# Tensor-engine prologue of the pipelined attention/recurrence phase: filler matmuls and a new order for the first tiles' work

A Trainium2 kernel in raw Bass, reviewed for correctness before it was run.

## The reference

~~~python
import numpy as np
import jax
import jax.numpy as jnp
def _softmax(x, axis=-1):
    return jax.nn.softmax(x, axis=axis)
def _gelu(x):
    return jax.nn.gelu(x, approximate=True)
def _silu(x):
    return jax.nn.silu(x)
def _sigmoid(x):
    return jax.nn.sigmoid(x)
def _layernorm(x, axis=-1, eps=1e-05):
    m = jnp.mean(x, axis=axis, keepdims=True)
    v = jnp.var(x, axis=axis, keepdims=True)
    return (x - m) / jnp.sqrt(v + eps)
def _scatter_add(tgt, idx, src, axis=0):
    return tgt.at[idx].add(src)
def _segment_sum(src, seg, n):
    return jax.ops.segment_sum(src, seg, n)
kernel_name = 'mk_adaln_attn_ffn_d1_seqx_r8_d73c9f'
def setup_inputs(seed: int=0):
    np.random.seed(seed)
    _w = jnp.asarray
    def _rec_inputs():
        import jax
        import jax.numpy as jnp
        _rk = jax.random.key(seed)
        x = -7.109e-05 + 0.9999 * jax.random.normal(jax.random.fold_in(_rk, 1), (32, 128, 128), jnp.float32)
        _lenS = 128 - jax.random.randint(jax.random.fold_in(_rk, 7), (32,), 0, max(1, 128 // 4) + 1, jnp.int32)
        _lenS2 = 128 - jax.random.randint(jax.random.fold_in(_rk, 8), (32,), 0, max(1, 128 // 4) + 1, jnp.int32)
        cond_1024 = 0.00782532 + 1.00527 * jax.random.normal(jax.random.fold_in(_rk, 11), (32, 128), jnp.float32)
        return (x, cond_1024)
    x, cond_1024 = _rec_inputs()
    def _L0_cond_setup():
        import jax, jax.numpy as jnp
        import numpy as np
        B, S, T = (8, 1024, 1)
        SRC_DIM = 128
        TGT_DIM = 128
        NUM_HEADS = 16
        key = jax.random.key(seed)
        ks = jax.random.split(key, 12)
        sc_in = 1.0 / np.sqrt(SRC_DIM)
        sc_tg = 1.0 / np.sqrt(TGT_DIM)
        return {'query': jax.random.normal(ks[0], (B, S, SRC_DIM), dtype=jnp.float32), 'target': jax.random.normal(ks[1], (B, T, TGT_DIM), dtype=jnp.float32), 'Wq': jax.random.normal(ks[2], (SRC_DIM, TGT_DIM), dtype=jnp.float32) * sc_in, 'bq': jax.random.normal(ks[3], (TGT_DIM,), dtype=jnp.float32) * 0.01, 'Wk': jax.random.normal(ks[4], (TGT_DIM, TGT_DIM), dtype=jnp.float32) * sc_tg, 'bk': jax.random.normal(ks[5], (TGT_DIM,), dtype=jnp.float32) * 0.01, 'Wv': jax.random.normal(ks[6], (TGT_DIM, TGT_DIM), dtype=jnp.float32) * sc_tg, 'bv': jax.random.normal(ks[7], (TGT_DIM,), dtype=jnp.float32) * 0.01, 'Wo': jax.random.normal(ks[8], (TGT_DIM, SRC_DIM), dtype=jnp.float32) * sc_tg, 'bo': jax.random.normal(ks[9], (SRC_DIM,), dtype=jnp.float32) * 0.01, 'num_heads': NUM_HEADS}
    _L0_cond_all = _L0_cond_setup()
    _L0_cond_in = {k: v for k, v in _L0_cond_all.items() if k in ('Wq', 'bq', 'Wk', 'bk', 'Wv', 'bv', 'Wo', 'bo')}
    del _L0_cond_all
    def _L0_attn_setup():
        import jax, jax.numpy as jnp
        import numpy as np
        DIM = 128
        HEADS = 16
        EPS = 1e-06
        key = jax.random.key(seed)
        ks = jax.random.split(key, 6)
        b, t = (2, 128)
        s = 1.0 / np.sqrt(DIM)
        return {'x': jax.random.normal(ks[0], (b, t, DIM), dtype=jnp.float32), 'Wq': jax.random.normal(ks[1], (DIM, DIM), dtype=jnp.float32) * s, 'Wk': jax.random.normal(ks[2], (DIM, DIM), dtype=jnp.float32) * s, 'Wv': jax.random.normal(ks[3], (DIM, DIM), dtype=jnp.float32) * s, 'Wo': jax.random.normal(ks[4], (DIM, DIM), dtype=jnp.float32) * s, 'bo': jax.random.normal(ks[5], (DIM,), dtype=jnp.float32) * 0.01}
    _L0_attn_all = _L0_attn_setup()
    _L0_attn_in = {k: v for k, v in _L0_attn_all.items() if k in ('Wq', 'Wk', 'Wv', 'Wo', 'bo')}
    del _L0_attn_all
    def _L0_cond2_setup():
        import jax, jax.numpy as jnp
        import numpy as np
        INPUT_DIM = 128
        LATENT_DIM = 128
        key = jax.random.key(seed)
        ks = jax.random.split(key, 8)
        B, T = (64, 64)
        concat_dim = INPUT_DIM + LATENT_DIM
        s = lambda fan_in: 1.0 / np.sqrt(fan_in)
        return {'x': jax.random.normal(ks[0], (B, T, INPUT_DIM), dtype=jnp.float32), 'h0': jax.random.normal(ks[1], (B, LATENT_DIM), dtype=jnp.float32), 'w_W': jax.random.uniform(ks[2], (concat_dim, 2 * LATENT_DIM), jnp.float32, -s(concat_dim), s(concat_dim)), 'w_b': jax.random.uniform(ks[3], (2 * LATENT_DIM,), jnp.float32, -s(concat_dim), s(concat_dim)), 'wx_W': jax.random.uniform(ks[4], (INPUT_DIM, LATENT_DIM), jnp.float32, -s(INPUT_DIM), s(INPUT_DIM)), 'wx_b': jax.random.uniform(ks[5], (LATENT_DIM,), jnp.float32, -s(INPUT_DIM), s(INPUT_DIM)), 'wh_W': jax.random.uniform(ks[6], (LATENT_DIM, LATENT_DIM), jnp.float32, -s(LATENT_DIM), s(LATENT_DIM)), 'wh_b': jax.random.uniform(ks[7], (LATENT_DIM,), jnp.float32, -s(LATENT_DIM), s(LATENT_DIM))}
    _L0_cond2_all = _L0_cond2_setup()
    _L0_cond2_in = {k: v for k, v in _L0_cond2_all.items() if k in ('w_W', 'w_b', 'wx_W', 'wx_b', 'wh_W', 'wh_b')}
    del _L0_cond2_all
    def _L0_ffn_setup():
        import jax, jax.numpy as jnp
        import numpy as np
        B, T, C = (4, 256, 128)
        NUM_EXPERTS = 8
        TOP_K = 2
        D_EXPERT = 4 * C * TOP_K // NUM_EXPERTS
        key = jax.random.key(seed)
        k0, k1, k2, k3 = jax.random.split(key, 4)
        x = jax.random.normal(k0, (B, T, C), dtype=jnp.float32)
        router_w = jax.random.normal(k1, (NUM_EXPERTS, C), dtype=jnp.float32) * 0.02
        w1_all = jax.random.normal(k2, (NUM_EXPERTS, C, D_EXPERT), dtype=jnp.float32) * 0.02
        w2_all = jax.random.normal(k3, (NUM_EXPERTS, D_EXPERT, C), dtype=jnp.float32) * 0.02
        return {'x': x, 'router_w': router_w, 'w1_all': w1_all, 'w2_all': w2_all}
    _L0_ffn_all = _L0_ffn_setup()
    _L0_ffn_in = {k: v for k, v in _L0_ffn_all.items() if k in ('router_w', 'w1_all', 'w2_all')}
    del _L0_ffn_all
    return {'x': x, 'cond_1024': cond_1024, 'L0_cond_Wq': _L0_cond_in['Wq'], 'L0_cond_bq': _L0_cond_in['bq'], 'L0_cond_Wk': _L0_cond_in['Wk'], 'L0_cond_bk': _L0_cond_in['bk'], 'L0_cond_Wv': _L0_cond_in['Wv'], 'L0_cond_bv': _L0_cond_in['bv'], 'L0_cond_Wo': _L0_cond_in['Wo'], 'L0_cond_bo': _L0_cond_in['bo'], 'L0_attn_Wq': _L0_attn_in['Wq'], 'L0_attn_Wk': _L0_attn_in['Wk'], 'L0_attn_Wv': _L0_attn_in['Wv'], 'L0_attn_Wo': _L0_attn_in['Wo'], 'L0_attn_bo': _L0_attn_in['bo'], 'L0_cond2_w_W': _L0_cond2_in['w_W'], 'L0_cond2_w_b': _L0_cond2_in['w_b'], 'L0_cond2_wx_W': _L0_cond2_in['wx_W'], 'L0_cond2_wx_b': _L0_cond2_in['wx_b'], 'L0_cond2_wh_W': _L0_cond2_in['wh_W'], 'L0_cond2_wh_b': _L0_cond2_in['wh_b'], 'L0_ffn_router_w': _L0_ffn_in['router_w'], 'L0_ffn_w1_all': _L0_ffn_in['w1_all'], 'L0_ffn_w2_all': _L0_ffn_in['w2_all']}
def reference(x, cond_1024, L0_cond_Wq, L0_cond_bq, L0_cond_Wk, L0_cond_bk, L0_cond_Wv, L0_cond_bv, L0_cond_Wo, L0_cond_bo, L0_attn_Wq, L0_attn_Wk, L0_attn_Wv, L0_attn_Wo, L0_attn_bo, L0_cond2_w_W, L0_cond2_w_b, L0_cond2_wx_W, L0_cond2_wx_b, L0_cond2_wh_W, L0_cond2_wh_b, L0_ffn_router_w, L0_ffn_w1_all, L0_ffn_w2_all):
    import jax
    import jax.numpy as jnp
    def _L0_cond_ref(query, target, Wq, bq, Wk, bk, Wv, bv, Wo, bo, num_heads):
        import jax, jax.numpy as jnp
        import numpy as np
        B, S, T = (8, 1024, 1)
        SRC_DIM = 128
        TGT_DIM = 128
        NUM_HEADS = 16
        b, s, _ = query.shape
        H = num_heads
        hd = Wq.shape[1] // H
        def shard(t):
            return t.reshape(b, -1, H, hd).transpose(0, 2, 1, 3)
        q = shard(query @ Wq + bq).reshape(b, H * s, hd)
        k = shard(target @ Wk + bk).reshape(b, H, hd).transpose(0, 2, 1)
        v = shard(target @ Wv + bv).reshape(b, H, hd)
        scores = jnp.einsum('bnd,bdh->bnh', q, k) / jnp.sqrt(jnp.asarray(hd, q.dtype))
        scores = jax.nn.softmax(scores, axis=-1)
        context = jnp.einsum('bnh,bhd->bnd', scores, v)
        context = context.transpose(0, 2, 1).reshape(b, s, H * hd)
        return context @ Wo + bo
    def _L0_attn_ref(x, Wq, Wk, Wv, Wo, bo):
        import jax, jax.numpy as jnp
        import numpy as np
        DIM = 128
        HEADS = 16
        EPS = 1e-06
        b, t, e = x.shape
        h = HEADS
        d = e // h
        q = x @ Wq
        k = x @ Wk
        v = x @ Wv
        mh = lambda z: z.reshape(b, t, h, d).transpose(0, 2, 1, 3)
        q, k, v = (mh(q), mh(k), mh(v))
        q = jax.nn.softmax(q, axis=-1)
        k = jax.nn.elu(k) + 1.0
        k_cumsum = jnp.cumsum(k, axis=1)[..., None]
        context = jnp.einsum('bhnd,bhne->bhnde', k, v)
        context = jnp.cumsum(context, axis=1)
        context = context / (k_cumsum + EPS)
        attn = jnp.einsum('bhnd,bhnde->bhne', q, context)
        attn = attn.transpose(0, 2, 1, 3).reshape(b, t, e)
        return attn @ Wo + bo
    def _L0_cond2_ref(x, h0, w_W, w_b, wx_W, wx_b, wh_W, wh_b):
        import jax, jax.numpy as jnp
        import numpy as np
        INPUT_DIM = 128
        LATENT_DIM = 128
        xT = jnp.swapaxes(x, 0, 1)
        def step(h, x_t):
            fused = jax.nn.sigmoid(jnp.concatenate([x_t, h], axis=-1) @ w_W + w_b)
            hidden_state, output_state = jnp.split(fused, 2, axis=-1)
            memory_state = x_t @ wx_W + wx_b + hidden_state * (h @ wh_W + wh_b)
            h_new = output_state * h + (1.0 - output_state) * jnp.tanh(memory_state)
            return (h_new, h_new)
        _, hs = jax.lax.scan(step, h0, xT)
        return jnp.swapaxes(hs, 0, 1)
    def _L0_ffn_ref(x, router_w, w1_all, w2_all):
        import jax, jax.numpy as jnp
        import numpy as np
        B, T, C = (4, 256, 128)
        NUM_EXPERTS = 8
        TOP_K = 2
        D_EXPERT = 4 * C * TOP_K // NUM_EXPERTS
        b, t, c = x.shape
        x_flat = x.reshape(-1, c)
        router_logits = x_flat @ router_w.T
        top_k_logits, top_k_idx = jax.lax.top_k(router_logits, TOP_K)
        router_probs = jax.nn.softmax(top_k_logits, axis=-1)
        hidden = jnp.einsum('nc,ecd->ned', x_flat, w1_all)
        hidden = jnp.square(jax.nn.relu(hidden))
        out_all = jnp.einsum('ned,edc->nec', hidden, w2_all)
        sel = jnp.take_along_axis(out_all, top_k_idx[:, :, None], axis=1)
        out = jnp.sum(sel * router_probs[:, :, None], axis=1)
        return out.reshape(b, t, c)
    x = x + _L0_attn_ref(_L0_cond_ref(x, cond_1024[:, None, :], L0_cond_Wq, L0_cond_bq, L0_cond_Wk, L0_cond_bk, L0_cond_Wv, L0_cond_bv, L0_cond_Wo, L0_cond_bo, 16), L0_attn_Wq, L0_attn_Wk, L0_attn_Wv, L0_attn_Wo, L0_attn_bo)
    x = x + _L0_ffn_ref(_L0_cond2_ref(x, cond_1024, L0_cond2_w_W, L0_cond2_w_b, L0_cond2_wx_W, L0_cond2_wx_b, L0_cond2_wh_W, L0_cond2_wh_b), L0_ffn_router_w, L0_ffn_w1_all, L0_ffn_w2_all)
    return x
_drawn_inputs = setup_inputs
def setup_inputs(seed=0):
    import zlib
    import numpy as np
    out = dict(_drawn_inputs(seed))
    spreads = {}
    factors = {'L0_cond_bq': 8.0,
     'L0_cond_bk': 8.0,
     'L0_cond_bv': 8.0,
     'L0_cond_bo': 8.0,
     'L0_attn_Wq': 7.764,
     'L0_attn_Wk': 3.754,
     'L0_attn_bo': 4.872,
     'L0_cond2_w_W': 8.0,
     'L0_cond2_w_b': 8.0,
     'L0_cond2_wx_W': 8.0,
     'L0_cond2_wx_b': 8.0,
     'L0_cond2_wh_W': 8.0,
     'L0_cond2_wh_b': 8.0,
     'L0_ffn_router_w': 8.0,
     'L0_ffn_w1_all': 8.0,
     'L0_ffn_w2_all': 8.0}
    for name, (base, spread) in spreads.items():
        noise = np.random.default_rng([zlib.crc32(name.encode()), seed]).standard_normal(out[name].shape)
        drawn = base * np.exp(spread * noise) if base else spread * noise
        out[name] = jnp.asarray(drawn.astype(out[name].dtype))
    for name, factor in factors.items():
        out[name] = (out[name] * factor).astype(out[name].dtype)
    return out
~~~

## The kernel before

This version passed the check below.

Parts that the change does not touch are left out, as marked.

~~~python
from contextlib import ExitStack
import concourse.bass as bass
from concourse import mybir
F32 = mybir.dt.float32
BF16 = mybir.dt.bfloat16
ALU = mybir.AluOpType
ACT = mybir.ActivationFunctionType
AX = mybir.AxisListType
B, S, C = 32, 128, 128
H, D = 16, 8
NE, DE = 8, 128
P = 128
STEPS = 4
TILES = S // STEPS
TOK = STEPS * B
GROUP = 4
EARLY = 4
PAIRS = B // 2
BODY = 4
LEAD = 4
PEEL = 4
UNROLL = 4
EPS = 1e-6
NONE = -3.0e38
SCALE = float(D) ** -0.5
# ... lines 26 to 40 left out
def adaln_attention_recurrence_moe(nc, x, cond, cWq, cbq, cWk, cbk, cWv, cbv, cWo, cbo, aWq, aWk, aWv, aWo, abo,
                                   w_W, w_b, wx_W, wx_b, wh_W, wh_b, router_w, w1_all, w2_all, out):
    with ExitStack() as ctx:
        def sb(name, shape, dt=F32):
            return ctx.enter_context(nc.sbuf_tensor(name, shape, dt))
        def sem(name):
            return ctx.enter_context(nc.semaphore(name))
        bank = [ctx.enter_context(nc.psum_tensor(f"bank{i}", [P, 512], F32)) for i in range(8)]
        Z, DV, MEM, TR, QKV, ATT, HID, OUT = bank
# ... lines 50 to 56 left out
        wxw, whw_raw, whw = sb("wxw", [P, P]), sb("whw_raw", [P, P]), sb("whw", [P, P])
        w1 = sb("w1", [P, NE, DE])
        w2 = sb("w2", [P, NE, C])
        rout_raw, routT = sb("rout_raw", [NE, P]), sb("routT", [P, NE])
# ... lines 61 to 82 left out
        XT = sb("XT", [P, B, S])
        CTX = sb("CTX", [P, S, B])
# ... lines 85 to 151 left out
        KV = [(cond_raw[:, :], cond), (cwk[:, :], cWk), (brow_kv[0:1, :], row(cbk)), (cwv[:, :], cWv),
              (brow_kv[1:2, :], row(cbv))]
        Q = [(cwq[:, :], cWq), (brow_q[:, :], row(cbq))]
        LATE = [
# ... lines 156 to 160 left out
            (rout_raw[:, :], router_w),
            (w1[:, :, :], w1_all.rearrange("e c d -> c e d")), (w2[:, :, :], w2_all.rearrange("e d c -> d e c"))]
        LATE_ALL = 16 * len(LATE)
        block = ctx.enter_context(nc.Block())
# ... lines 165 to 172 left out
        def hidden_bank(t, half):
            return (QKV, ATT)[half] if is_last(t) else HID
        def out_bank(t):
            return Z if is_last(t) else OUT
# ... lines 177 to 208 left out
        def _(pool):
# ... lines 210 to 214 left out
            def band(t, lo, hi, pattern, mult):
                link(pool.affine_select(out=t, in_=t, compare_op=ALU.is_ge, fill=0.0, base=-lo,
                                        pattern=pattern, channel_multiplier=mult))
                link(pool.affine_select(out=t, in_=t, compare_op=ALU.is_ge, fill=0.0, base=hi,
                                        pattern=[[-s, k] for s, k in pattern], channel_multiplier=-mult))
            link(pool.memset(ident[:, :], 1.0))
# ... lines 221 to 235 left out
            link(pool.memset(pairs[:, :, :], 1.0))
            link(pool.affine_select(out=pairs[:, :, 0], in_=pairs[:, :, 0], compare_op=ALU.is_ge, fill=0.0, base=2,
                                    pattern=[[0, TOK]], channel_multiplier=-1))
            pool.memset(top[:, NE:], NONE)
# ... lines 240 to 285 left out
            def weigh(t, p, half):
                a, b = half * D // 2, (half + 1) * D // 2
                pool.wait_ge(kv_sum, 4 * t + 2 + 2 * half)
                if half == 0:
                    pool.wait_ge(qn_done, t + 1)
                    at_least(pool, a_red, 2 * t)
                pool.tensor_tensor(
                    qc[:, a:b, :, :], kvs[:, a * D:b * D, :].rearrange("p (d e) h -> p d e h", d=D // 2),
                    qn[:, p, a:b, :].unsqueeze(2).broadcast_to([P, D // 2, D, H]), ALU.mult).then_inc(qc_done, 1)
            def add_halves(t):
                pool.wait_ge(qc_done, 2 * t + 2)
                pool.tensor_tensor(qc[:, 0:D // 2, :, :], qc[:, 0:D // 2, :, :], qc[:, D // 2:, :, :], ALU.add)\
                    .then_inc(qh_done, 1)
            def ramp():
                keys(0, 0)
                outer(0, 0, 0)
            def iteration(t, p, has):
                q = 1 - p
                if has(0):
                    outer(t, p, 1)
                if has(1):
                    keys(t + 1, q)
                if has(0):
                    queries(t, p)
                    weigh(t, p, 0)
                    weigh(t, p, 1)
                    add_halves(t)
                if has(1):
                    outer(t + 1, q, 0)
            def finale():
                pass
            pipeline(pool, ramp, iteration, finale)
        @block.tensor
        def _(pe):
            def mm(dst, w, rhs, start=True):
                return pe.matmul(dst, w, rhs, start=start, stop=True, skip_group_check=True)
            def x_T(g, half, it):
                pe.wait_ge(x_in[half], 16 * it + 16)
                at_least(pe, xT_sb, g)
                for j in range(GROUP):
                    last = pe.transpose(bank[6][:, j * P:(j + 1) * P], xin[:, half, j, :], ident[:, :])
                last.then_inc(xT_ps, 1)
            def q_of(g):
                pe.wait_ge(xT_sb, g + 1)
                at_least(pe, q_sb, g)
                mm(bank[7][:, :], cwq[:, :], XT[:, ds(GROUP * g, GROUP), :].rearrange("p b s -> p (b s)"))\
                    .then_inc(q_ps, 1)
            pe.wait_ge(ident_ok, 1)
            pe.wait_ge(w_kv, 16 * len(KV))
            pe.transpose(bank[0][:, 0:B], cond_raw[:, :], ident[0:B, 0:B])
            pe.transpose(bank[0][:, B:B + 2], brow_kv[:, :], ident[0:2, 0:2]).then_inc(ct_ps, 1)
            pe.wait_ge(ct_sb, 2)
            mm(bank[1][:, 0:B], cwk[:, :], condT[:, :])
            mm(bank[1][:, B:2 * B], cwv[:, :], condT[:, :]).then_inc(kv_ps, 1)
            x_T(0, 0, 0)
            pe.wait_ge(w_q, 16 * len(Q))
            pe.transpose(bank[0][:, 0:1], brow_q[:, :], ident[0:1, 0:1]).then_inc(bq_ps, 1)
            pe.wait_ge(consts, 1)
            pe.wait_ge(kvm, 1)
            mm(keys_early, rep_d[:, :], kmask[:, :, 0:EARLY]).then_inc(kr_ps, 1)
            q_of(0)
            pe.wait_ge(kvm, 2)
            mm(bank[3][:, 0:D * B], rep_h[:, :], vmask[:, :, :].rearrange("p d b -> p (d b)")).then_inc(vr_ps, 1)
            def scores(u, k, g):
                if k % 2 == 0:
                    pe.wait_ge(q_sb, g + 1)
                if isinstance(u, int) and u == 0:
                    pe.wait_ge(kbd0_ok, 2)
                    pe.wait_ge(bq_sb, 1)
                else:
                    pe.wait_ge(kbd_ok, 2 * u)
                at_least(pe, s_sub, u - 1)
                for i in range(2):
                    j = 2 * (k % 2) + i
                    last = mm(bank[k % 2][:, i * H * H:(i + 1) * H * H], qT[:, k // 2, j * P:(j + 1) * P],
                              kbd[:, j, :, :].rearrange("p h g -> p (h g)"))
                last.then_inc(s_ps, 1)
            def probs_T(u, k):
                pe.wait_ge(s_exp, u + 1)
                at_least(pe, pT_sb, u - 1)
                for j in range(4):
                    last = pe.transpose(bank[2 + k % 2][:, j * P:(j + 1) * P], sexp[:, k % 2, j * P:(j + 1) * P],
                                        ident[:, :])
                last.then_inc(pT_ps, 1)
            def context(u, k):
                pe.wait_ge(pT_sb, u + 1)
                at_least(pe, c_sb, u - 1)
                pe.wait_ge(vbd_ok, u + 1)
                for i in range(2):
                    dst = bank[4 + k % 2][:, i * 144:(i + 1) * 144].rearrange("p (d j l) -> p d j l", d=D + 1, j=2)
                    for j in range(2):
                        last = mm(dst[:, :, j, :], pT[:, k % 2, (2 * i + j) * P:(2 * i + j + 1) * P],
                                  vbd[:, ds(2 * u + i, 1), :, :].rearrange("p o d h -> p (o d) h"))
                last.then_inc(c_ps, 1)
            def first(it, start, end):
                for k in range(BODY):
                    u = BODY * it + k
                    ahead = k % 2 == 0 and not (end and k)
                    if not (end and k == BODY - 1):
                        scores(u + 1, (k + 1) % BODY, 2 * it + (k + 1) // 2)
                    if ahead:
                        q_of(2 * it + k // 2 + 1)
                    probs_T(u, k)
                    if not (start and k == 0):
                        context(u - 1, (k - 1) % BODY)
                    if k % 2 and not end:
                        x_T(2 * it + 2 + k // 2, k // 2, it + 1)
            pe.wait_ge(kr_sb, 1)
            scores(0, 0, 0)
            pe.wait_ge(kvm, 3)
            x_T(1, 1, 0)
            mm(keys_late, rep_d[:, :], kmask[:, :, EARLY:]).then_inc(kr_ps, 1)
            first(0, True, False)
            with pe.Fori(1, PAIRS // BODY - 1) as it:
                first(it, False, False)
            first(PAIRS // BODY - 1, False, True)
            pe.wait_ge(w_late, LATE_ALL)
            pe.wait_ge(xT_sb, B // GROUP)
            pe.transpose(bank[6][:, 0:NE], rout_raw[:, :], ident[0:NE, 0:NE])
            pe.transpose(bank[6][:, NE:NE + 2], brow_o[:, :], ident[0:2, 0:2]).then_inc(rt_ps, 1)
            context(PAIRS - 1, BODY - 1)
            pe.wait_ge(consts, 2)
            pe.wait_ge(aw_ok, 3)
            pe.wait_ge(rt_sb, 2)
            pe.wait_ge(c_sb, PAIRS)
            def h_of(p):
                return h2[:, p, :, :, 1].rearrange("p l b -> p (l b)")
            def y(t):
                at_least(pe, qkv_sb, t)
                mm(QKV[:, 0:P], cwo[:, :], CTXf[:, ds(TOK * t, TOK)]).then_inc(y_ps, 1)
            def qkv_of(t):
                pe.wait_ge(y_sb, t + 1)
                mm(QKV[:, P:], yT[:, :], aw[:, :, :].rearrange("p w n -> p (w n)")).then_inc(qkv_ps, 1)
            def att_T(t):
                pe.wait_ge(a_red, 2 * t + 2)
                at_least(pe, x1_done, t)
                at_least(pe, x1t_sb, t)
                pe.transpose(ATT[:, 0:P], att[:, :, :].rearrange("p h e -> p (h e)"), ident[:, :]).then_inc(aT_ps, 1)
            def project_out(t):
                pe.wait_ge(aT_sb, t + 1)
                mm(ATT[:, P:2 * P], awo[:, :], attT[:, :]).then_inc(p_ps, 1)
            def x_rows(t, p):
                pe.wait_ge(x1_done, t + 1)
                pe.transpose(ATT[:, 2 * P:3 * P], x1T[:, p, :, :].rearrange("p l b -> p (l b)"), ident[:, :])\
                    .then_inc(x1t_ps, 1)
            def gates_x(t, p):
                xs = x1T[:, p, :, :].rearrange("p l b -> p (l b)")
                if isinstance(t, int) and t == 0:
                    pe.wait_ge(gb_in, 16 * 9)
                    pe.wait_ge(h_init, 2)
                pe.wait_ge(x1_done, t + 1)
                at_least(pe, ga_done, STEPS * t)
                mm(Z[:, 0:TOK], zbias[:, 0:P], ones[:, :])
                mm(Z[:, TOK:2 * TOK], zbias[:, P:2 * P], ones[:, :], start=False)
                mm(Z[:, 0:TOK], gwx[:, 0:P], xs, start=False)
                mm(Z[:, TOK:2 * TOK], gwx[:, P:2 * P], xs, start=False)
            def memory_x(t, p):
                xs = x1T[:, p, :, :].rearrange("p l b -> p (l b)")
                odd = MEM[:, 1:2 * TOK:2]
                at_least(pe, m_done, STEPS * t)
                mm(MEM[:, 0:2 * TOK], mbias[:, :], pairs[:, :, :].rearrange("p n i -> p (n i)"))
                mm(odd, wxw[:, :], xs, start=False).then_inc(xz_done, 1)
            def logits(t, p):
                pe.wait_ge(h_done, STEPS * t + STEPS)
                at_least(pe, hsq_sb, 2 * t - 1)
                mm(TR[:, 0:NE], h_of(p), routT[:, :]).then_inc(l_ps, 1)
            def hidden(t, p, half):
                pe.wait_ge(h_done, STEPS * t + STEPS)
                if not is_last(t):
                    at_least(pe, hid_sb, 2 * t + half)
                mm(hidden_bank(t, half)[:, :], h_of(p), w1[:, 4 * half:4 * half + 4, :].rearrange("p e d -> p (e d)"))\
                    .then_inc(hid_ps, 1)
            def hidden_T(t, half):
                pe.wait_ge(hid_sb, 2 * t + half + 1)
                at_least(pe, hsq_sb, 2 * t + half)
                if half and not is_last(t):
                    pe.wait_ge(l_out, t + 2)
                for j in range(4):
                    last = pe.transpose(TR[:, j * P:(j + 1) * P], hid[:, half, j, :], ident[:, :])
                last.then_inc(hT_ps, 1)
            def experts_out(t, half):
                pe.wait_ge(hsq_sb, 2 * t + half + 1)
                if half == 0 and not is_last(t):
                    at_least(pe, res_done, NE * t)
                for j in range(4):
                    last = mm(out_bank(t)[:, 0:C], hsq[:, half, j * P:(j + 1) * P], w2[:, 4 * half + j, :],
                              start=half == 0 and j == 0)
                last.then_inc(o_ps, 1)
            def h_before(p, s):
                return h2[:, p, s - 1, :, 1] if s else h2[:, 1 - p, STEPS - 1, :, 1]
            def step_gates(t, p, s):
                at_least(pe, h_done, STEPS * t + s)
                h = h_before(p, s)
                col = s * B
                mm(Z[:, col:col + B], gwh[:, 0:P], h, start=False)
                mm(Z[:, TOK + col:TOK + col + B], gwh[:, P:2 * P], h, start=False).then_inc(z_ps, 1)
            def step_memory(t, p, s):
                h = h_before(p, s)
                mm(MEM[:, 2 * s * B:2 * (s + 1) * B], whw[:, :], h.unsqueeze(2).broadcast_to([P, B, 2]),
                   start=False).then_inc(g_ps, 1)
            def ramp():
                y(0)
                qkv_of(0)
                y(1)
                qkv_of(1)
                y(2)
                qkv_of(2)
                att_T(0)
                project_out(0)
                x_rows(0, 0)
                y(3)
                qkv_of(3)
            def iteration(t, p, has):
                q = 1 - p
                if has(4):
                    y(t + 4)
                if has(-2):
                    hidden(t - 2, p, 1)
                if has(0):
                    gates_x(t, p)
                    memory_x(t, p)
                    step_gates(t, p, 0)
                    step_memory(t, p, 0)
                if has(-1):
                    logits(t - 1, q)
                if has(1):
                    att_T(t + 1)
                if has(-2):
                    experts_out(t - 2, 0)
                if has(1):
                    project_out(t + 1)
                if has(0):
                    step_gates(t, p, 1)
                    step_memory(t, p, 1)
                if has(-1):
                    hidden(t - 1, q, 0)
                if has(-2):
                    hidden_T(t - 2, 1)
                if has(4):
                    qkv_of(t + 4)
                if has(0):
                    step_gates(t, p, 2)
                    step_memory(t, p, 2)
                if has(-2):
                    experts_out(t - 2, 1)
                if has(-1):
                    hidden_T(t - 1, 0)
                if has(1):
                    x_rows(t + 1, q)
                if has(0):
                    step_gates(t, p, 3)
                    step_memory(t, p, 3)
            def finale():
                hidden(30, 0, 1)
                experts_out(30, 0)
                logits(31, 1)
                hidden(31, 1, 0)
                hidden_T(30, 1)
                experts_out(30, 1)
                hidden_T(31, 0)
                hidden(31, 1, 1)
                experts_out(31, 0)
                hidden_T(31, 1)
                experts_out(31, 1)
            pipeline(pe, ramp, iteration, finale)
        @block.scalar
        def _(act):
            act.preload_act_table(ACT.Exp)
            def group_T(g):
                act.wait_ge(xT_ps, g + 1)
                act.activation(XT[:, ds(GROUP * g, GROUP), :].rearrange("p b s -> p (b s)"), bank[6][:, :], ACT.Copy)\
                    .then_inc(xT_sb, 1)
            def group_q(g, half):
                act.wait_ge(q_ps, g + 1)
                at_least(act, s_ps, 2 * (g - 1))
                act.activation(qT[:, half, :], bank[7][:, :], ACT.Identity, bias=bcol[:, 0:1]).then_inc(q_sb, 1)
            def exps(u, k):
                act.wait_ge(s_sub, u + 1)
                at_least(act, pT_ps, u - 1)
                act.activation(sexp[:, k % 2, :], ssub[:, k % 2, :, :].rearrange("p h g -> p (h g)"), ACT.Exp,
                               scale=SCALE).then_inc(s_exp, 1)
            def probs_out(u, k):
                act.wait_ge(pT_ps, u + 1)
                at_least(act, c_ps, u - 1)
                act.activation(pT[:, k % 2, :], bank[2 + k % 2][:, :], ACT.Copy).then_inc(pT_sb, 1)
            def first(it, end):
                for k in range(BODY):
                    ahead = k % 2 == 0 and not (end and k)
                    exps(BODY * it + k, k)
                    if ahead:
                        group_q(2 * it + k // 2 + 1, 1 - k // 2)
                    probs_out(BODY * it + k, k)
                    if k % 2 and not end:
                        group_T(2 * it + 2 + k // 2)
            act.wait_ge(ct_ps, 1)
            act.activation(condT[:, :], bank[0][:, 0:B], ACT.Copy).then_inc(ct_sb, 1)
            act.activation(bcol[:, 1:3], bank[0][:, B:B + 2], ACT.Copy).then_inc(ct_sb, 1)
            act.wait_ge(kv_ps, 1)
            act.wait_ge(ct_sb, 2)
            for i in range(2):
                act.activation(kvT[:, i, :], bank[1][:, i * B:(i + 1) * B], ACT.Identity, bias=bcol[:, i + 1:i + 2])\
                    .then_inc(kv_sb, 1)
            group_T(0)
            act.wait_ge(bq_ps, 1)
            act.activation(bcol[:, 0:1], bank[0][:, 0:1], ACT.Copy).then_inc(bq_sb, 1)
            act.wait_ge(kr_ps, 1)
            act.activation(kr[:, :, 0:EARLY], keys_early, ACT.Copy).then_inc(kr_sb, 1)
            act.wait_ge(bq_sb, 1)
            group_q(0, 0)
            act.wait_ge(vr_ps, 1)
            act.activation(vr[:, 0:D, :].rearrange("p d b -> p (d b)"), bank[3][:, 0:D * B], ACT.Copy)\
                .then_inc(vr_sb, 1)
            group_T(1)
            act.wait_ge(kr_ps, 2)
            act.activation(kr[:, :, EARLY:], keys_late, ACT.Copy).then_inc(kr_sb, 1)
            first(0, False)
            with act.Fori(1, PAIRS // BODY - 1) as it:
                first(it, False)
            first(PAIRS // BODY - 1, True)
            act.wait_ge(rt_ps, 1)
            act.activation(routT[:, ::-1], bank[6][:, 0:NE], ACT.Copy).then_inc(rt_sb, 1)
            act.activation(bcol[:, 3:5], bank[6][:, NE:NE + 2], ACT.Copy).then_inc(rt_sb, 1)
            def y_out(t):
                act.wait_ge(y_ps, t + 1)
                at_least(act, qkv_ps, t)
                act.activation(yT[:, :], QKV[:, 0:P], ACT.Identity, bias=bcol[:, 3:4]).then_inc(y_sb, 1)
            def qkv_out(t, p):
                act.wait_ge(qkv_ps, t + 1)
                at_least(act, kv_done, 2 * (t - 1))
                act.activation(nk[:, p, :, :].rearrange("p d h -> p (d h)"), QKV[:, 2 * P:3 * P], ACT.Relu, scale=-1.0)\
                    .then_inc(nk_done, 1)
                act.activation(qkv[:, p, 1, :, :].rearrange("p d h -> p (d h)"), QKV[:, 2 * P:3 * P], ACT.Relu)
                act.activation(qkv[:, p, 0:3:2, :, :].rearrange("p w d h -> p w (d h)"),
                               QKV[:, P:].rearrange("p (w n) -> p w n", w=3)[:, 0:3:2, :], ACT.Copy)\
                    .then_inc(qkv_sb, 1)
            def exp_qk(t, p):
                act.wait_ge(ex_ready, t + 1)
                act.wait_ge(nk_done, t + 1)
                at_least(act, qn_done, t - 1)
                act.activation(ex[:, p, 0, :, :], ex_in[:, :, :], ACT.Exp)
                act.activation(ex[:, p, 1, :, :], nk[:, p, :, :], ACT.Exp, scale=-1.0).then_inc(ex_done, 1)
            def att_out(t):
                act.wait_ge(aT_ps, t + 1)
                at_least(act, p_ps, t)
                act.activation(attT[:, :], ATT[:, 0:P], ACT.Copy).then_inc(aT_sb, 1)
            def x_rows_out(t):
                act.wait_ge(x1t_ps, t + 1)
                act.activation(x1[:, ds(t, 1), :].rearrange("p o c -> p (o c)"), ATT[:, 2 * P:3 * P], ACT.Copy)\
                    .then_inc(x1t_sb, 1)
            def relu(t, p, half, some):
                if some == 0:
                    act.wait_ge(hid_ps, 2 * t + half + 1)
                    act.wait_ge(gw_done, t + 1)
                    at_least(act, hT_ps, 2 * t + half - 1)
                for j in range(2 * some, 2 * some + 2):
                    e = 4 * half + j
                    last = act.activation(hid[:, half, j, :], hidden_bank(t, half)[:, j * DE:(j + 1) * DE], ACT.Relu,
                                          scale=gw[:, p, NE - 1 - e:NE - e])
                if some:
                    last.then_inc(hid_sb, 1)
            def square(t, half):
                act.wait_ge(hT_ps, 2 * t + half + 1)
                at_least(act, o_ps, 2 * t + half - 1)
                act.activation(hsq[:, half, :], TR[:, :], ACT.Square).then_inc(hsq_sb, 1)
            def taken_sum(t, p):
                act.wait_ge(gw_done, t + 1)
                at_least(act, gr_done, t)
                act.activation(gw2[:, :], gw[:, p, :], ACT.Square, accum_out=gsum[:, :]).then_inc(gs_done, 1)
            def gate_exp(t, p):
                act.wait_ge(l_dl, t + 1)
                act.activation(gw[:, p, :], dl[:, :], ACT.Exp, scale=0.5).then_inc(gw_done, 1)
            def gates(t, p, s):
                n = STEPS * t + s
                col = s * B
                act.wait_ge(z_ps, n + 1)
                act.activation(gt[:, :, :, 1], Z[:, 0:2 * TOK].rearrange("p (g n) -> p g n", g=2)[:, :, col:col + B],
                               ACT.Tanh, scale=0.5).then_inc(ga_done, 1)
            def memory_tanh(t, s):
                n = STEPS * t + s
                act.wait_ge(m_done, n + 1)
                act.activation(tm[:, :, 1], mem[:, :, 1], ACT.Tanh).then_inc(tm_done, 1)
            def ramp():
                y_out(0)
                qkv_out(0, 0)
                exp_qk(0, 0)
                y_out(1)
                qkv_out(1, 1)
                y_out(2)
                exp_qk(1, 1)
                att_out(0)
                x_rows_out(0)
                qkv_out(2, 0)
                y_out(3)
                exp_qk(2, 0)
                qkv_out(3, 1)
            def iteration(t, p, has):
                q = 1 - p
                if has(-2):
                    relu(t - 2, p, 1, 0)
                if has(0):
                    gates(t, p, 0)
                if has(3):
                    exp_qk(t + 3, q)
                if has(1):
                    att_out(t + 1)
                if has(0):
                    memory_tanh(t, 0)
                if has(-2):
                    relu(t - 2, p, 1, 1)
                if has(0):
                    gates(t, p, 1)
                if has(4):
# ... lines 698 to 1015 left out
_INS = ["x", "cond_1024", "L0_cond_Wq", "L0_cond_bq", "L0_cond_Wk", "L0_cond_bk", "L0_cond_Wv", "L0_cond_bv",
# ... lines 1017 to 1019 left out
_OUTS = [((B, S, C), "float32")]
def kernel(**inputs):
# ... lines 1022 to 1027 left out
    for name in _INS:
        a = _np.ascontiguousarray(inputs[name])
        arrays[f"in_{name}_dram"] = a
        args.append(nc.dram_tensor(f"in_{name}_dram", a.shape, _mybir.dt.from_np(a.dtype), kind="ExternalInput").ap())
    for i, (shape, dtype) in enumerate(_OUTS):
        dt = _mybir.dt.from_np(_np.dtype(dtype))
        args.append(nc.dram_tensor(f"out_{i}_dram", shape, dt, kind="ExternalOutput").ap())
# ... lines 1035 to 1038 left out
~~~

## The change

The prologue of the second phase leaves the tensor engine idle between short dependent matmuls, so its clock can fall back to the slow state. The change adds a helper `fill(n)` that issues dummy matmuls from the resident `w1` weights into the `HID` bank, which is not yet in use, to keep the array busy through those waits. It also moves the projections of tile 3 ahead of tile 0's attention transpose, output projection and row transpose. All four leading tiles are then projected in one run before the steady loop begins.

~~~diff
--- before.py
+++ after.py
@@ -482,20 +482,35 @@
             def step_memory(t, p, s):
                 h = h_before(p, s)
                 mm(MEM[:, 2 * s * B:2 * (s + 1) * B], whw[:, :], h.unsqueeze(2).broadcast_to([P, B, 2]),
                    start=False).then_inc(g_ps, 1)
+            def fill(n):
+                for _ in range(n):
+                    mm(HID[:, 0:2 * P], w1[:, 0, :], w1[:, 0:2, :].rearrange("p e d -> p (e d)"))
             def ramp():
+                fill(3)
                 y(0)
+                fill(1)
                 qkv_of(0)
+                fill(2)
                 y(1)
+                fill(1)
                 qkv_of(1)
+                fill(2)
                 y(2)
+                fill(1)
                 qkv_of(2)
+                fill(2)
+                y(3)
+                fill(1)
+                qkv_of(3)
+                fill(6)
                 att_T(0)
+                fill(1)
                 project_out(0)
+                fill(1)
                 x_rows(0, 0)
-                y(3)
-                qkv_of(3)
+                fill(1)
             def iteration(t, p, has):
                 q = 1 - p
                 if has(4):
                     y(t + 4)
~~~

## The check

The check is the build for the chip, then a run in the instruction-level simulator with its race detector on. The run must end, and the outputs must be finite and agree with the reference within bounds. The ways it can end:

A. it passes
B. a data race: two accesses to the same memory (SBUF, PSUM or DRAM) that nothing orders, a PSUM bank conflict among them
C. a semaphore race: a wait that different increments can meet, or an increment or clear that is not ordered with a wait and can change what the wait sees
D. deadlock or hang: instructions wait on each other for ever, whether the build finds the cycle, the simulator stops, or the run times out
E. NaN or inf turns up in an output or on the way
F. wrong values: finite, but they differ from the reference by more than the check allows
G. a read of memory that was never written or still holds another tile's data, or an access out of bounds
H. the build refuses the kernel: no space, an operand or instruction that the hardware rules do not allow, or a check of the builder such as low-precision accumulation
I. the chip stops the program with an error

## The review, before the run

**Order of PE against ACT in the ramp (least trusted).** The change edits only the tensor engine's `ramp()`. The scalar engine's `ramp()` is outside the hunk and keeps its order: `y_out(0)`, `qkv_out(0, 0)`, `exp_qk(0, 0)`, `y_out(1)`, `qkv_out(1, 1)`, `y_out(2)`, `exp_qk(1, 1)`, `att_out(0)`, `x_rows_out(0)`, `qkv_out(2, 0)`, `y_out(3)`, `exp_qk(2, 0)`, `qkv_out(3, 1)`.

PE now issues `y(0) qkv_of(0) y(1) qkv_of(1) y(2) qkv_of(2) y(3) qkv_of(3) att_T(0) project_out(0) x_rows(0, 0)`, with fills between.

Semaphore counts:
- `y(t)` begins with `at_least(pe, qkv_sb, t)`. For t = 1 it needs 1, from `qkv_out(0)`. For t = 2 it needs 2, from `qkv_out(1)`. ACT reaches both without any attention result.
- `qkv_of(2)` needs `y_sb` at 3. ACT's `y_out(2)` gives it, ahead of `att_out(0)`.
- `y(3)` needs `qkv_sb` at 3. The shown increment of `qkv_sb` is one per `qkv_out`, so the third comes from `qkv_out(2, 0)`.
- In ACT's queue `qkv_out(2, 0)` stands behind `att_out(0)`, which opens with `act.wait_ge(aT_ps, t + 1)`, that is `aT_ps >= 1`.
- `aT_ps` is raised by `att_T(0)` on PE, which now stands behind `y(3)`.

The cycle is PE `y(3)` → ACT `qkv_out(2, 0)` → ACT `att_out(0)` → PE `att_T(0)` → PE `y(3)`. Both queues run in program order, so neither side can pass. `x_rows_out(0)` closes a second cycle through `x1t_ps` and `x_rows(0, 0)`.

In the old order `att_T(0)`, `project_out(0)` and `x_rows(0, 0)` stood before `y(3)`, matching ACT. The body of `at_least` is not shown. Its uses with zero or negative counts imply that it skips only those, so a count of 3 must wait. The wait is also needed, since `y(3)` overwrites `QKV[:, 0:P]` and shares the bank that ACT reads.

**`HID` bank under the fills.** `HID` is `bank[6]`. Its earlier uses are the x transposes and the router and bias transposes. `pe.wait_ge(xT_sb, B // GROUP)` covers ACT's reads of the first. `pe.wait_ge(rt_sb, 2)` covers both ACT reads of the second, and it precedes the ramp. No bank conflict is found.

**Later use of `HID`.** The first `hidden(0, p, 0)` writes the bank from the same engine, in order, with `start=True`, so filler sums do not leak. ACT reads it only after `hid_ps`, and the fills raise no semaphore, so no count shifts.

**Fill operands.** `w1` is in `LATE`, and `pe.wait_ge(w_late, LATE_ALL)` precedes the ramp. The stationary operand is 128×128 and the moving operand is 128×256. The output is 256 fp32 columns, within one 2 KiB bank. The dtype matches the kernel's own `w1` matmuls.

**Accumulation bits.** `start=True` clears bits only in `bank[6]`, per the Trainium skill's "PSUM — Partial Sum Buffer". No accumulation group is open there during the ramp. Open groups in `Z` and `MEM` start later and in other banks.

**Other counts.** `qkv_of(3)` needs `y_sb` at 4, from `y_out(3)`, which also lies behind `att_out(0)` on ACT. It would block for the same reason if `y(3)` were somehow passed.

**Numerics, NaN, uninitialised reads.** No output consumes the filler results, and the real arithmetic is unchanged. Nothing is found here, and the run does not get that far.

Moving `att_out(0)` and `x_rows_out(0)` behind `qkv_out(3, 1)` on ACT, or leaving `y(3)` after `x_rows(0, 0)` on PE, would remove this cycle. The first would still need the vector and Pool orders checked.

Chances: A 3%, B 1%, C 1%, D 93%, E 0%, F 1%, G 0%, H 1%, I 0%.

Forecast: D.

## The result

The version deadlocked.

~~~text
DeadlockException: Deadlock detected!
simulate(): machine quiescent with 45 timeline(s) still parked — deadlock:
  core 0 I-1018: parked on DeviceAcquire { device: Engine { engine: PE, component: WAIT_STAGE }, role: OTHER, parts: DeviceParts { mask: 65535, mode: 0 } }
  core 0 I-1018: parked on SemWait { wait: SyncWait { sync_type: semaphore, id: 147, ant_name: Some("qkv_sb"), wait_mode: sem_ge_imm, wait_value: Some(3), wait_reg: None }, receive_overhead_ns: 29 }
  core 0 I-1019: parked on DeviceAcquire { device: Engine { engine: PE, component: WAIT_STAGE }, role: OTHER, parts: DeviceParts { mask: 65535, mode: 0 } }
  core 0 I-1021: parked on DeviceAcquire { device: Engine { engine: PE, component: WAIT_STAGE }, role: OTHER, parts: DeviceParts { mask: 65535, mode: 0 } }
  core 0 I-1022: parked on DeviceAcquire { device: Engine { engine: PE, component: WAIT_STAGE }, role: OTHER, parts: DeviceParts { mask: 65535, mode: 0 } }
  core 0 I-1023: parked on DeviceAcquire { device: Engine { engine: PE, component: WAIT_STAGE }, role: OTHER, parts: DeviceParts { mask: 65535, mode: 0 } }
  core 0 I-1024: parked on DeviceAcquire { device: Engine { engine: PE, component: WAIT_STAGE }, role: OTHER, parts: DeviceParts { mask: 65535, mode: 0 } }
  core 0 I-1025: parked on DeviceAcquire { device: Engine { engine: PE, component: WAIT_STAGE }, role: OTHER, parts: DeviceParts { mask: 65535, mode: 0 } }
  core 0 I-1026: parked on DeviceAcquire { device: Engine { engine: PE, component: WAIT_STAGE }, role: OTHER, parts: DeviceParts { mask: 65535, mode: 0 } }
  core 0 I-1027: parked on DeviceAcquire { device: Engine { engine: PE, component: ISSUE_QUEUE }, role: OTHER, parts: DeviceParts { mask: 65535, mode: 0 } }
  core 0 I-114: parked on SemWait { wait: SyncWait { sync_type: semaphore, id: 112, ant_name: Some("res_done"), wait_mode: sem_ge_imm, wait_value: Some(8), wait_reg: None }, receive_overhead_ns: 0 }
  core 0 I-2191: parked on SemWait { wait: SyncWait { sync_type: semaphore, id: 162, ant_name: Some("aT_ps"), wait_mode: sem_ge_imm, wait_value: Some(1), wait_reg: None }, receive_overhead_ns: 8 }
  core 0 I-2193: parked on DeviceAcquire { device: Engine { engine: Activation, component: WAIT_STAGE }, role: OTHER, parts: DeviceParts { mask: 65535, mode: 0 } }
  core 0 I-2195: parked on DeviceAcquire { device: Engine { engine: Activation, component: WAIT_STAGE }, role: OTHER, parts: DeviceParts { mask: 65535, mode: 0 } }
[cut]
~~~

## The repair

A later version passed the same check. Against the failing version:

~~~diff
--- before.py
+++ after.py
@@ -401,19 +401,18 @@
             first(PAIRS // BODY - 1, False, True)
             pe.wait_ge(w_late, LATE_ALL)
             pe.wait_ge(xT_sb, B // GROUP)
             pe.transpose(bank[6][:, 0:NE], rout_raw[:, :], ident[0:NE, 0:NE])
             pe.transpose(bank[6][:, NE:NE + 2], brow_o[:, :], ident[0:2, 0:2]).then_inc(rt_ps, 1)
             context(PAIRS - 1, BODY - 1)
             pe.wait_ge(consts, 2)
             pe.wait_ge(aw_ok, 3)
             pe.wait_ge(rt_sb, 2)
-            pe.wait_ge(c_sb, PAIRS)
             def h_of(p):
                 return h2[:, p, :, :, 1].rearrange("p l b -> p (l b)")
             def y(t):
                 at_least(pe, qkv_sb, t)
                 mm(QKV[:, 0:P], cwo[:, :], CTXf[:, ds(TOK * t, TOK)]).then_inc(y_ps, 1)
             def qkv_of(t):
                 pe.wait_ge(y_sb, t + 1)
                 mm(QKV[:, P:], yT[:, :], aw[:, :, :].rearrange("p w n -> p (w n)")).then_inc(qkv_ps, 1)
             def att_T(t):
@@ -482,40 +481,40 @@
             def step_memory(t, p, s):
                 h = h_before(p, s)
                 mm(MEM[:, 2 * s * B:2 * (s + 1) * B], whw[:, :], h.unsqueeze(2).broadcast_to([P, B, 2]),
                    start=False).then_inc(g_ps, 1)
             def fill(n):
                 for _ in range(n):
                     mm(HID[:, 0:2 * P], w1[:, 0, :], w1[:, 0:2, :].rearrange("p e d -> p (e d)"))
             def ramp():
                 fill(3)
+                pe.wait_ge(c_sb, PAIRS)
                 y(0)
                 fill(1)
                 qkv_of(0)
                 fill(2)
                 y(1)
                 fill(1)
                 qkv_of(1)
                 fill(2)
                 y(2)
                 fill(1)
                 qkv_of(2)
-                fill(2)
-                y(3)
-                fill(1)
-                qkv_of(3)
-                fill(6)
+                fill(12)
                 att_T(0)
                 fill(1)
                 project_out(0)
                 fill(1)
                 x_rows(0, 0)
                 fill(1)
+                y(3)
+                fill(1)
+                qkv_of(3)
             def iteration(t, p, has):
                 q = 1 - p
                 if has(4):
                     y(t + 4)
                 if has(-2):
                     hidden(t - 2, p, 1)
                 if has(0):
                     gates_x(t, p)
                     memory_x(t, p)
~~~

## Which parts matter

Each of these was run through the same check:

- the repair without its part at lines 410 to 410 (from `pe.wait_ge(c_sb, PAIRS)`) of the failing version: passed the check
- only the part of the repair at lines 410 to 410 (from `pe.wait_ge(c_sb, PAIRS)`) of the failing version: failed with a data race ("PsumBankConflict: PSUM bank conflict (core 0): PE WRITE(bank4) and the earlier DVE READ(bank4) both use PSUM bank 4, partitions 0-31, and nothing orders them: the earlier instruction is DVE instruction #83 and engine PE is only synchronized with DVE instructions through #82. Two engines may not access one 2048-byte PSUM bank within the same 32-partition quadrant at the same time, reads included and whether or not their bytes overlap (here partitions 0-127 on DVE and 0-127 on PE): the bank is one single-ported RAM per partition and the hardware does not a")
- the repair without its part at lines 491 to 491 (from `y(0)`) of the failing version: failed with a data race ("PsumBankConflict: PSUM bank conflict (core 0): PE WRITE(bank4) and the earlier DVE READ(bank4) both use PSUM bank 4, partitions 0-31, and nothing orders them: the earlier instruction is DVE instruction #83 and engine PE is only synchronized with DVE instructions through #82. Two engines may not access one 2048-byte PSUM bank within the same 32-partition quadrant at the same time, reads included and whether or not their bytes overlap (here partitions 0-127 on DVE and 0-127 on PE): the bank is one single-ported RAM per partition and the hardware does not a")
- only the part of the repair at lines 491 to 491 (from `y(0)`) of the failing version: deadlocked, as before
- only the part of the repair at lines 502 to 506 (from `fill(2)`) of the failing version: deadlocked, as before
- only the part of the repair at lines 513 to 513 (from `def iteration(t, p, has):`) of the failing version: deadlocked, as before

## Why

The fault is the new place of `y(3)` and `qkv_of(3)` in the tensor engine's `ramp()`. The scalar engine's `ramp()` was not changed to match.

Code order on PE in the failing version: `qkv_of(2)`, `fill(2)`, `y(3)`, `fill(1)`, `qkv_of(3)`, `fill(6)`, `att_T(0)`, and later `x_rows(0, 0)`. Code order on ACT: `qkv_out(1, 1)`, `y_out(2)`, `exp_qk(1, 1)`, `att_out(0)`, `x_rows_out(0)`, `qkv_out(2, 0)`, `y_out(3)`.

`y(3)` carries `at_least(pe, qkv_sb, t)` with t = 3. Each `qkv_out` raises `qkv_sb` by one. `qkv_out(0, 0)` and `qkv_out(1, 1)` bring it to 2, and the third increment belongs to `qkv_out(2, 0)`. On ACT that call stands behind `att_out(0)`, which opens with `act.wait_ge(aT_ps, t + 1)`, so it needs 1. The only increment of `aT_ps` shown is in `att_T`, and `att_T(0)` stands behind `y(3)` on PE.

So PE waits for ACT's third `qkv_sb`, and ACT waits for PE's first `aT_ps`. The tool shows both halves: PE's I-1018 parked on `qkv_sb` with `wait_value: Some(3)`, and I-2191 parked on `aT_ps` with `wait_value: Some(1)`. Apart from I-1018's own, the entries for the PE and Activation `WAIT_STAGE` and for the PE `ISSUE_QUEUE` are instructions held behind these two.

Two more waits would close the same loop. `x_rows_out(0)` needs `x1t_ps` from `x_rows(0, 0)`. `qkv_of(3)` needs `y_sb` at 4, from `y_out(3)`, which is also behind `att_out(0)`.

In the repair, two parts belong together. At lines 502 to 506, `fill(12)` replaces the block that held `y(3)` and `qkv_of(3)`. At line 513, `y(3)`, `fill(1)`, `qkv_of(3)` return after `x_rows(0, 0)`. PE's order then agrees with ACT's again, which is a real cure.

Either part alone deadlocked. With only the insertion, the early `y(3)` is still there. With only the removal, tile 3 is never projected. By the code, `y_out(3)` then lacks its fourth `y_ps`, and a following `y(4)` would lack the fourth `qkv_sb`. The tool text of those two runs is not shown.

The other two parts move `pe.wait_ge(c_sb, PAIRS)` from line 410 to just before `y(0)`, so that three fills can run ahead of it. They have nothing to do with the deadlock. The repair without the removal at 410 passed, and the wait added at 491 alone deadlocked as before.

The wait itself is needed in one of the two places. Without it, both runs report a conflict on bank 4, which is `QKV`. Of `c_sb`, the last `context`, for pair 15, asks for no more than 14. Pair 14 (k = 2) writes `bank[4 + k % 2]`, which is bank 4, so the unordered read is most likely DVE's read of pair 14 (the DVE code is left out), and the next PE write there by the code is `y(0)`'s.

The smallest repair the evidence supports is lines 502 to 506 and line 513 together, with the wait left at 410 (that exact pair not run). The nearest run adds only a second wait for the same count. The change from `fill(2)` and `fill(6)` to `fill(12)` plays no part in the cycle.

Not settled: who issued I-114, parked on `res_done` at 8, since the list is cut and that code is left out. It is most likely work further down the pipeline.

## On a chip

It would hang on a chip too. The Trainium skill's "TensorE: Matmul & The Clock Gate" has matmuls start and complete in program order and ACT as a strict FIFO, so neither engine could get past its wait. "Debugging Trainium Hangs" lists unsatisfiable semaphore waits among the causes of kernel hangs, with the run ending in an execution timeout; no chip run is shown.

## The review in hindsight

The forecast was right, and so was the cause. The deciding step was to lay ACT's unchanged `ramp()` beside PE's new one and ask which call makes `qkv_sb` reach 3: "In ACT's queue `qkv_out(2, 0)` stands behind `att_out(0)`". The two waits it named are both in the tool's list, with values 3 and 1.

It inferred the behaviour of `at_least` from its uses, and the printed wait value of 3 confirms the part that mattered, that a count of 3 does wait. Its clearance of the fills in `HID` agrees with the repaired version, which keeps fills there and passes.

One small looseness is in the proposed fix, "leaving `y(3)` after `x_rows(0, 0)` on PE". It names only `y(3)`, although `qkv_of(3)` must move with it, as the review's own line on `y_sb` at 4 implies. The repair moves both. The alternative of reordering ACT was not run.

## What to carry to other kernels

When work is reordered on one engine of a hand-synchronised kernel, write the other engines' queues beside it and check that every moved wait is still met by an increment that does not stand behind something now later on the first engine. Count the wait value, then find the exact call that gives the last increment and everything ahead of it in its queue. When a wait is moved to let filler work run earlier, check which bank the next real write uses: here dropping the `c_sb` wait before `y(0)` gave a PSUM bank conflict.
